# A change to a kernel

A Trainium2 kernel in raw Bass. Each change is traced through the code before it is run; then its result is given, and at the end why.

## The inputs

From the reference program:

~~~python
kernel_name = 'mk_decoder_postln_d1_seqx_r8_6a964c'
~~~

The reference program's inputs, by name, type and shape:

~~~text
x: float32 [4, 256, 256]
fside_BxS2xS2_0: float32 [4, 256, 256]
ctx_1024: float32 [4, 256, 128]
L0_attn_Lambda_unconstrained_re: float32 [32]
L0_attn_Lambda_im: float32 [32]
L0_attn_B_re: float32 [32, 256]
L0_attn_B_im: float32 [32, 256]
L0_attn_C_re: float32 [256, 32]
L0_attn_C_im: float32 [256, 32]
L0_attn_D: float32 [256]
L0_attn_log_Delta: float32 [64]
L0_ffn_gate_up_proj: float32 [8, 352, 256]
L0_ffn_down_proj: float32 [8, 256, 176]
L0_ffn_router_w: float32 [8, 256]
~~~

## The kernel

This version passes the check below. Parts that the changes do not touch are left out, as marked.

~~~python
from contextlib import ExitStack
import math
import concourse.bass as bass
from concourse import mybir
F32 = mybir.dt.float32
F32R = mybir.dt.float32r
BF16 = mybir.dt.bfloat16
I32 = mybir.dt.int32
U32 = mybir.dt.uint32
ALU = mybir.AluOpType
ACT = mybir.ActivationFunctionType
AX = mybir.AxisListType
P = 128
B = 4
S = 256
D = 256
TT = S // P
DC = D // P
# ... lines 19 to 21 left out
E = 8
H = 176
GU = 2 * H
EH = E * H
HC = EH // P
GUW = E + E * GU
SLOTS = TT * E
BANKS = 3
# ... lines 30 to 40 left out
assert EH % P == 0 and TT * E + GU <= 512
def decoder_block(nc, x, xT, wT, dwT, bT, c1, c2, params, d_rows, guT, dpT, out):
    with ExitStack() as ctx:
        def sb(name, shape, dt=F32):
            return ctx.enter_context(nc.sbuf_tensor(name, shape, dt))
        def sem(name):
            return ctx.enter_context(nc.semaphore(name))
        ps_gu = ctx.enter_context(nc.psum_tensor("ps_gu", [P, BANKS, 512], F32))
# ... lines 49 to 53 left out
        u_tok = sb("u_tok", [P, TT, D])
        u_feat = sb("u_feat", [P, DC, S])
        w_feat = sb("w_feat", [P, DC, 2 * I2])
        dw_feat = sb("dw_feat", [P, D])
        bt = sb("bt", [P, DC, P])
        c1_raw, c2_raw = sb("c1_raw", [P, D]), sb("c2_raw", [P, D])
        cw1, cw2 = sb("cw1", [P, D]), sb("cw2", [P, D])
        d_raw, d_plus1 = sb("d_raw", [P, D]), sb("d_plus1", [P, D])
# ... lines 62 to 64 left out
        dp_raw = sb("dp_raw", [P, HC, D])
        dp_hi, dp_lo = sb("dp_hi", [P, HC, D], F32R), sb("dp_lo", [P, HC, D], F32R)
        ident, ones = sb("ident", [P, P]), sb("ones", [P, P])
        times = sb("times", [P, S])
        expert_no = sb("expert_no", [P, E])
# ... lines 70 to 80 left out
        u_res = sb("u_res", [P, TT, D])
        s1, x1 = sb("s1", [P, TT, D]), sb("x1", [P, TT, D])
# ... lines 83 to 88 left out
        xq_r, wq_r = sb("xq_r", [P, TT, D]), sb("wq_r", [P, 2, D])
# ... lines 90 to 95 left out
        as2, dws2 = sb("as2", [P, S]), sb("dws2", [P, D])
        qmax2, qsc2, qinv2 = sb("qmax2", [P, 4]), sb("qsc2", [P, 4]), sb("qinv2", [P, 4])
        aq_r, dq_r = sb("aq_r", [P, TT, I2]), sb("dq_r", [P, DC, I2])
        aq, dq = sb("aq", [P, S], BF16), sb("dq", [P, D], BF16)
        diag2 = sb("diag2", [P, 2, P])
        scale_rows2 = sb("scale_rows2", [P, D])
# ... lines 102 to 113 stand in the diff
        hid_hi, hid_lo = sb("hid_hi", [P, HC, P], F32R), sb("hid_lo", [P, HC, P], F32R)
        s3, y3 = sb("s3", [P, D]), sb("y3", [P, TT, D])
        st3, mv3, rs3 = sb("st3", [P, 6]), sb("mv3", [P, 2]), sb("rs3", [P, 2])
        l_par, l_bt, l_c, l_d, l_gu, l_dp = (sem(n) for n in ("l_par", "l_bt", "l_c", "l_d", "l_gu", "l_dp"))
        l_uf, l_ut, l_w, l_dw = (sem(n) for n in ("l_uf", "l_ut", "l_w", "l_dw"))
        consts_ready, cw_ready, weights_hi, weights_lo = (
            sem(n) for n in ("consts_ready", "cw_ready", "weights_hi", "weights_lo"))
        delta_ready, ln_ready, decay_log_ready, decay_ready, cycles_ready, trig_ready, table_ready = (
            sem(n) for n in ("delta_ready", "ln_ready", "decay_log_ready", "decay_ready", "cycles_ready",
                             "trig_ready", "table_ready"))
        dve_chain, act_chain, pool_chain = sem("dve_chain"), sem("act_chain"), sem("pool_chain")
        guh_ready = sem("guh_ready")
        (p_done, z_ready, zc_ready, zs_ready, y_done, ures_ready, var1_ready, rstd1_ready, x1_ready, x1T_done,
         w_max_done, ratio_ready, smooth_ready, xs_ready, ws_ready, xsT_done, wsT_done, qsc_ready, diag_ready,
         xqr_ready, wqr_ready, xqT_done, wqT_done, xq_ready, wq_ready, h_done, rows_done, rows_ready,
# ... lines 129 to 142 stand in the diff
        moe_done, moe_read, var3_ready, rstd3_ready, y3_ready = (
            sem(n) for n in ("moe_done", "moe_read", "var3_ready", "rstd3_ready", "y3_ready"))
        stored = [sem("stored0"), sem("stored1")]
        NG = len(GROUPS)
        def first(b):
            return isinstance(b, int) and b == 0
# ... lines 149 to 196 left out
        def _(pe):
# ... lines 198 to 201 left out
            def gate_up(b, k):
                t, e = divmod(k, E)
                if k == 0:
                    pe.wait_ge(x2hi_ready, b + 1)
                    pe.wait_ge(x2lo_ready, b + 1)
                    if first(b):
                        pe.wait_ge(weights_hi, 1)
                        pe.wait_ge(weights_lo, 2)
                if k >= BANKS:
                    pe.wait_ge(hid_ready, b * SLOTS + k - BANKS + 1)
                lo = 0 if k == 0 else E
                for c in range(DC):
                    tok, col = slice(t * P, (t + 1) * P), slice(lo + e * GU, E + (e + 1) * GU)
                    last = split_matmul(ps_gu[:, k % BANKS, lo:E + GU], x2_hi[:, c, tok], x2_lo[:, c, tok],
                                        gu_hi[:, c, col], gu_lo[:, c, col], c == 0, c == DC - 1)
                if k == 0:
                    for c in range(DC):
                        tok = slice(P, TT * P)
                        last = split_matmul(ps_gu[:, 0, E + GU:E + GU + E], x2_hi[:, c, tok], x2_lo[:, c, tok],
                                            gu_hi[:, c, 0:E], gu_lo[:, c, 0:E], c == 0, c == DC - 1)
                last.then_inc(gu_done, 1)
            def hid_transpose(b, t, g):
                lo, hi = GROUPS[g]
                pe.wait_ge(hid_ready, b * SLOTS + t * E + EXPERTS_OF_GROUP[g])
# ... lines 226 to 232 left out
            def down(b, t, g):
# ... lines 234 to 237 left out
                for c in range(lo, hi):
                    last = split_matmul(ps_out[:, 0:D], hid_hi[:, c], hid_lo[:, c], dp_hi[:, c], dp_lo[:, c],
# ... lines 240 to 248 left out
            def row_broadcast(dst, dg, done):
                for i in range(2):
                    last = pe.matmul(dst[:, i * P:(i + 1) * P], ones[:], dg[:, i], start=True, stop=True)
                last.then_inc(done, 1)
            def state_in(b):
                pe.wait_ge(l_uf, 16 * (b + 1))
                for c in range(DC):
                    last = pe.matmul(ps_s[:, 0:S], bt[:, c], u_feat[:, c], start=(c == 0), stop=(c == DC - 1))
                last.then_inc(p_done, 1)
            def state_out(b):
                pe.wait_ge(zc_ready, b + 1)
                pe.wait_ge(zs_ready, b + 1)
                for t in range(TT):
                    pe.matmul(ps_s[:, t * D:(t + 1) * D], zc[:, t * P:(t + 1) * P], cw1[:], start=True, stop=False)
                    last = pe.matmul(ps_s[:, t * D:(t + 1) * D], zs[:, t * P:(t + 1) * P], cw2[:],
                                     start=False, stop=True)
                last.then_inc(y_done, 1)
            def x1_transpose(b):
                pe.wait_ge(x1_ready, b + 1)
                transpose_to(ps_s, blocks(x1, TT, DC), x1T_done)
            def smooth_transpose(b):
                pe.wait_ge(xs_ready, b + 1)
                transpose_to(ps_b, blocks(xs, DC, TT), xsT_done)
                pe.wait_ge(ws_ready, b + 1)
                transpose_to(ps_a, blocks(ws, DC, 2), wsT_done)
            def quant_transpose(b):
                pe.wait_ge(xqr_ready, b + 1)
                transpose_to(ps_b, blocks(xq_r, TT, DC), xqT_done)
                pe.wait_ge(wqr_ready, b + 1)
                transpose_to(ps_a, blocks(wq_r, 2, DC), wqT_done)
            def expert_in(b):
# ... lines 280 to 288 left out
            def smooth2_transpose(b):
                pe.wait_ge(as2_ready, b + 1)
                transpose_to(ps_a, [as2[:, t * P:(t + 1) * P] for t in range(TT)], as2T_done)
                transpose_to(ps_b, [dws2[:, c * P:(c + 1) * P] for c in range(DC)], dws2T_done)
            def quant2_transpose(b):
                pe.wait_ge(aqr_ready, b + 1)
                transpose_to(ps_a, [aq_r[:, t] for t in range(TT)], aqT_done)
                pe.wait_ge(dqr_ready, b + 1)
                transpose_to(ps_b, [dq_r[:, c] for c in range(DC)], dqT_done)
            def expert_out(b):
                pe.wait_ge(aq_ready, b + 1)
                pe.wait_ge(dq_ready, b + 1)
                for t in range(TT):
                    last = pe.matmul(ps_a[:, t * D:(t + 1) * D], aq[:, t * P:(t + 1) * P], dq[:],
                                     start=True, stop=True)
                last.then_inc(out2_done, 1)
                pe.wait_ge(diag2_ready, b + 1)
                row_broadcast(ps_b, diag2, rows2_done)
            def x2_transpose(b):
# ... lines 308 to 355 stand in the diff
                    down(m, 1, 1)
# ... lines 357 to 362 stand in the diff
            pe.wait_ge(consts_ready, 1)
            state_in(0)
# ... lines 365 to 370 stand in the diff
            body(B - 2, B - 1, None)
            body(B - 1, None, None)
        @block.scalar
        def _(act):
            steps = [0]
            def then(ins):
                steps[0] += 1
                ins.then_inc(act_chain, 1)
                act.wait_ge(act_chain, steps[0])
            def silu(b, k):
                act.wait_ge(gu_done, b * SLOTS + k + 1)
                act.activation(sil[:, k % BANKS], ps_gu[:, k % BANKS, E:E + H], ACT.Silu).then_inc(sil_ready, 1)
            def hid_hi_copy(b, t, g):
                lo, hi = GROUPS[g]
                act.wait_ge(hidT_done, b * TT * NG + t * NG + g + 1)
                act.activation(hid_hi[:, lo:hi], ps_tr[:, 0:(hi - lo) * P].rearrange("p (c m) -> p c m", m=P),
                               ACT.Copy).then_inc(hid_hi_ready, 1)
            def smooth_x(b):
                act.wait_ge(smooth_ready, b + 1)
                for c in range(DC):
                    last = act.activation(xs[:, c], ps_s[:, c * S:(c + 1) * S], ACT.Copy,
                                          scale=smooth[:, 1, c:c + 1])
                last.then_inc(xs_ready, 1)
            def smooth_w(b):
                for c in range(DC):
                    last = act.activation(ws[:, c], w_feat[:, c], ACT.Copy, scale=smooth[:, 0, c:c + 1])
                last.then_inc(ws_ready, 1)
            def quant_x(b):
                act.wait_ge(qsc_ready, b + 1)
                for t in range(TT):
                    last = act.activation(xq_r[:, t], ps_b[:, t * D:(t + 1) * D], ACT.Identity,
                                          scale=qinv[:, t:t + 1], bias=round_bias[:])
                last.then_inc(xqr_ready, 1)
            def unround(b):
                act.wait_ge(xqT_done, b + 1)
                act.activation(xq[:], ps_b[:].rearrange("p (c s) -> p c s", c=DC), ACT.Identity,
                               bias=unround_bias[:]).then_inc(xq_ready, 1)
                act.wait_ge(wqT_done, b + 1)
                act.activation(wq[:], ps_a[:].rearrange("p (c s) -> p c s", c=DC), ACT.Identity,
                               bias=unround_bias[:]).then_inc(wq_ready, 1)
            def rows_copy(b):
                act.wait_ge(rows_done, b + 1)
                act.activation(scale_rows[:], ps_a[:, 0:S], ACT.Copy).then_inc(rows_ready, 1)
            def expert_silu(b):
                act.wait_ge(gate_ready, b + 1)
                act.activation(sgate[:], gate[:], ACT.Silu).then_inc(sgate_ready, 1)
            def quant_a(b):
                act.wait_ge(qsc2_ready, b + 1)
                for t in range(TT):
                    last = act.activation(aq_r[:, t], ps_a[:, t * I2:(t + 1) * I2], ACT.Identity,
                                          scale=qinv2[:, t:t + 1], bias=round_bias[:])
                last.then_inc(aqr_ready, 1)
            def unround2(b):
                act.wait_ge(aqT_done, b + 1)
                act.activation(aq[:], ps_a[:, 0:S], ACT.Identity, bias=unround_bias[:]).then_inc(aq_ready, 1)
                act.wait_ge(dqT_done, b + 1)
                act.activation(dq[:], ps_b[:, 0:D], ACT.Identity, bias=unround_bias[:]).then_inc(dq_ready, 1)
            def rows2_copy(b):
                act.wait_ge(rows2_done, b + 1)
                act.activation(scale_rows2[:], ps_b[:, 0:D], ACT.Copy).then_inc(rows2_ready, 1)
            def x2_hi_copy(b):
                act.wait_ge(x2T_done, b + 1)
                if not first(b):
                    act.wait_ge(gu_done, b * SLOTS)
                act.activation(x2_hi[:], ps_b[:].rearrange("p (c s) -> p c s", c=DC),
                               ACT.Copy).then_inc(x2hi_ready, 1)
            def gap_tanh(b):
# ... lines 438 to 470 stand in the diff
                if b is not None:
                    x2_hi_copy(b)
                if m is not None:
# ... lines 474 to 482 stand in the diff
            act.activation(sv[:, 2:3], sv[:, 1:2], ACT.Ln, bias=1.0).then_inc(ln_ready, 1)
            act.wait_ge(cycles_ready, 1)
            act.activation(cos_t[:], cyc[:, 5], ACT.Sin, scale=TWO_PI)
            act.activation(sin_t[:], cyc[:, 4], ACT.Sin, scale=TWO_PI).then_inc(trig_ready, 1)
            act.wait_ge(l_gu, 16)
            for c in range(DC):
                act.activation(gu_hi[:, c], gu_raw[:, c], ACT.Copy).then_inc(guh_ready, 1)
            smooth_x(0)
            smooth_w(0)
            act.wait_ge(l_dp, 16)
            act.activation(dp_hi[:], dp_raw[:], ACT.Copy).then_inc(weights_hi, 1)
            quant_x(0)
            unround(0)
            rows_copy(0)
            expert_silu(0)
# ... lines 498 to 507 stand in the diff
            body(B - 1, None, None)
        @block.gpsimd
        def _(pool):
            steps = [0]
            def then(ins):
                steps[0] += 1
                ins.then_inc(pool_chain, 1)
                pool.wait_ge(pool_chain, steps[0])
# ... lines 516 to 518 left out
            def residual(b):
                pool.wait_ge(l_ut, 16 * (b + 1))
                if not first(b):
# ... lines 522 to 528 left out
            def rstd(n, var_ready, mv, rs, ready):
                pool.wait_ge(var_ready, n)
                then(pool.tensor_tensor(rs[:, 0], mv[:, :, 1], ln_eps[:], ALU.add))
                pool.tensor_tensor(rs[:, 1], rs[:, 0], minus_half[:], ALU.pow).then_inc(ready, 1)
            def smoothing(b):
                pool.wait_ge(ratio_ready, b + 1)
                for i in range(2):
                    last = pool.tensor_tensor(smooth[:, i], ratio[:], half_pair[:, i], ALU.pow)
                last.then_inc(smooth_ready, 1)
            def smoothing2(b):
                pool.wait_ge(ratio2_ready, b + 1)
                for i in range(2):
                    last = pool.tensor_tensor(smooth2[:, i:i + 1], ratio2[:], half_pair[:, i, 0:1], ALU.pow)
                last.then_inc(smooth2_ready, 1)
            def diagonals(n, sc_ready, sc, dg, ready):
                pool.wait_ge(sc_ready, n)
# ... lines 545 to 550 stand in the diff
                    pool.wait_ge(moe_read, TT * b)
                pool.tensor_tensor(x2_res[:], x2[:], ones[:, 0:1].broadcast_to([P, TT, D]),
                                   ALU.mult).then_inc(x2res_ready, 1)
            def rstd_out(b, t):
                pool.wait_ge(var3_ready, b * TT + t + 1)
                then(pool.tensor_tensor(rs3[:, 0:1], mv3[:, 1:2], ln_eps[:, 0:1], ALU.add))
                pool.tensor_tensor(rs3[:, 1:2], rs3[:, 0:1], minus_half[:, 0:1], ALU.pow).then_inc(rstd3_ready, 1)
            def body(m, b, s):
# ... lines 559 to 562 left out
                if s is not None:
                    zs_product(s)
                if b is not None:
                    smoothing2(b)
                if s is not None:
# ... lines 568 to 579 stand in the diff
                    keep_x2(b)
            pool.memset(euler[:], EULER)
            pool.memset(minus_half[:], -0.5)
            pool.memset(ln_eps[:], LN_EPS)
            pool.memset(half_pair[:, 0], 0.5)
# ... lines 585 to 587 left out
            then(pool.memset(ones[:], 1.0))
# ... lines 589 to 595 left out
            pool.iota(expert_no[:], [[1, E]], base=0, channel_multiplier=0, allow_small_or_imprecise_dtypes=True)
# ... lines 597 to 605 left out
            then(pool.tensor_scalar(d_plus1[:], d_raw[:], 1.0, 1.0, ALU.mult, ALU.add))
            pool.wait_ge(l_c, 32)
            pool.tensor_scalar(cw1[:], c1_raw[:], signs[:, 0:1], 1.0, ALU.mult, ALU.mult)
            pool.tensor_scalar(cw2[:], c2_raw[:], -2.0, 1.0, ALU.mult, ALU.mult).then_inc(cw_ready, 1)
            residual(0)
            zs_product(0)
            rstd(1, var1_ready, mv1, rs1, rstd1_ready)
# ... lines 613 to 618 stand in the diff
            down_lo(0, 3)
            zs_product(1)
            down_lo(3, 5)
            smoothing2(0)
# ... lines 623 to 631 stand in the diff
                body(b - 1, b, b + 1)
                restart()
            body(B - 2, B - 1, None)
            body(B - 1, None, None)
        @block.vector
        def _(dve):
            steps = [0]
            def then(ins):
                steps[0] += 1
                ins.then_inc(dve_chain, 1)
                dve.wait_ge(dve_chain, steps[0])
# ... lines 643 to 645 left out
            def hidden(b, k):
                t, e = divmod(k, E)
                dve.wait_ge(sil_ready, b * SLOTS + k + 1)
# ... lines 649 to 651 left out
                dve.scalar_tensor_tensor(hid[:, e * H:(e + 1) * H], sil[:, k % BANKS], combine[:, t, e:e + 1],
                                         ps_gu[:, k % BANKS, E + H:E + GU], ALU.mult, ALU.mult).then_inc(hid_ready, 1)
            def hid_lo_sub(b, t, g):
                lo, hi = GROUPS[g]
                dve.wait_ge(hid_hi_ready, b * TT * NG + t * NG + g + 1)
                dve.tensor_tensor(hid_lo[:, lo:hi], ps_tr[:, 0:(hi - lo) * P].rearrange("p (c m) -> p c m", m=P),
                                  hid_hi[:, lo:hi], ALU.subtract).then_inc(hid_lo_ready, 1)
            def moe_sum(b, t):
                dve.wait_ge(moe_done, b * TT + t + 1)
                dve.wait_ge(x2res_ready, b + 1)
                ins = dve.tensor_tensor(s3[:], ps_out[:, 0:D], x2_res[:, t], ALU.add)
# ... lines 663 to 666 left out
            def moe_norm(b, t):
                dve.wait_ge(rstd3_ready, b * TT + t + 1)
                if not first(b):
                    dve.wait_ge(stored[t], 16 * b)
                dve.tensor_scalar(y3[:, t], s3[:], mv3[:, 0:1], rs3[:, 1:2], ALU.subtract,
                                  ALU.mult).then_inc(y3_ready, 1)
            def weight_max(b):
                dve.wait_ge(l_w, 16 * (b + 1))
                dve.tensor_reduce(amax_w[:, 0:DC], w_feat[:], AX.X, ALU.max, apply_absolute_value=True)
            def weight_max2(b):
                dve.wait_ge(l_dw, 16 * (b + 1))
                then(dve.tensor_reduce(amax_w[:, DC:DC + 1], dw_feat[:], AX.X, ALU.max, apply_absolute_value=True))
                then(dve.tensor_scalar(amax_w[:], amax_w[:], Q_EPS, None, ALU.max))
                then(dve.reciprocal(rec_w[:], amax_w[:]))
            def state_scan(b):
                dve.wait_ge(p_done, b + 1)
                then(dve.tensor_tensor(v_in[:], ps_s[:, 0:S], table[:], ALU.mult))
                if not first(b):
                    dve.wait_ge(zs_ready, b)
                dve.tensor_tensor_scan(z[:], sv[:, 7:8].broadcast_to([P, S]), v_in[:], 0.0, ALU.mult,
                                       ALU.add).then_inc(z_ready, 1)
# ... lines 688 to 695 left out
                last.then_inc(ready, 1)
            def state_sum(b):
                dve.wait_ge(y_done, b + 1)
                dve.wait_ge(ures_ready, b + 1)
                then(dve.tensor_tensor(s1[:], ps_s[:].rearrange("p (t d) -> p t d", t=TT), u_res[:], ALU.add))
# ... lines 701 to 706 stand in the diff
                last.then_inc(x1_ready, 1)
            def smooth_ratio(b):
                dve.wait_ge(x1T_done, b + 1)
                then(dve.tensor_reduce(amax_x[:], ps_s[:].rearrange("p (c s) -> p c s", c=DC), AX.X, ALU.max,
                                       apply_absolute_value=True))
                then(dve.scalar_tensor_tensor(ratio[:], amax_x[:], Q_EPS, rec_w[:, 0:DC], ALU.max, ALU.mult))
                dve.tensor_scalar(ratio[:], ratio[:], Q_EPS * Q_EPS, None, ALU.max).then_inc(ratio_ready, 1)
            def quant_scales(b):
# ... lines 715 to 722 left out
            def quant_w(b):
                dve.wait_ge(qsc_ready, b + 1)
                for h in range(2):
                    last = dve.tensor_scalar(wq_r[:, h], ps_a[:, h * D:(h + 1) * D], qinv[:, 2 + h:3 + h], ROUND,
                                             ALU.mult, ALU.add)
                last.then_inc(wqr_ready, 1)
            def gate_up_scale(b):
                dve.wait_ge(h_done, b + 1)
                dve.wait_ge(rows_ready, b + 1)
                dve.scalar_tensor_tensor(gate[:], ps_b[:, 0:S], qsc[:, 2:3], scale_rows[:], ALU.mult,
                                         ALU.mult).then_inc(gate_ready, 1)
                then(dve.scalar_tensor_tensor(up[:], ps_b[:, S:2 * S], qsc[:, 3:4], scale_rows[:], ALU.mult,
                                              ALU.mult))
            def expert_act(b):
                dve.wait_ge(sgate_ready, b + 1)
                then(dve.tensor_tensor(act2[:], sgate[:], up[:], ALU.mult))
                then(dve.tensor_reduce(amax_a[:], act2[:], AX.X, ALU.max, apply_absolute_value=True))
                then(dve.scalar_tensor_tensor(ratio2[:], amax_a[:], Q_EPS, rec_w[:, DC:DC + 1], ALU.max, ALU.mult))
                dve.tensor_scalar(ratio2[:], ratio2[:], Q_EPS * Q_EPS, None, ALU.max).then_inc(ratio2_ready, 1)
            def smooth2_both(b):
                dve.wait_ge(smooth2_ready, b + 1)
                dve.tensor_scalar(as2[:], act2[:], smooth2[:, 1:2], None, ALU.mult)
                dve.tensor_scalar(dws2[:], dw_feat[:], smooth2[:, 0:1], None, ALU.mult).then_inc(as2_ready, 1)
            def quant_scales2(b):
# ... lines 747 to 750 left out
                then(dve.tensor_reduce(qmax2[:, 2:4], ps_b[:, 0:D].rearrange("p (t d) -> p t d", t=2), AX.X,
# ... lines 752 to 755 left out
                for c in range(DC):
                    last = dve.tensor_scalar(dq_r[:, c], ps_b[:, c * I2:(c + 1) * I2], qinv2[:, 2 + c:3 + c],
                                             ROUND, ALU.mult, ALU.add)
                last.then_inc(dqr_ready, 1)
            def expert_sum(b):
                dve.wait_ge(out2_done, b + 1)
                dve.wait_ge(rows2_ready, b + 1)
                for t in range(TT):
# ... lines 764 to 770 stand in the diff
            def x2_norm(b):
                dve.wait_ge(rstd2_ready, b + 1)
                if not first(b):
                    dve.wait_ge(x2res_ready, b)
                for t in range(TT):
                    last = dve.tensor_scalar(x2[:, t], s2[:, t], mv2[:, t, 0:1], rs2[:, 1, t:t + 1],
                                             ALU.subtract, ALU.mult)
                last.then_inc(x2_ready, 1)
            def x2_lo_sub(b):
                dve.wait_ge(x2hi_ready, b + 1)
                dve.tensor_tensor(x2_lo[:], ps_b[:].rearrange("p (c s) -> p c s", c=DC), x2_hi[:],
# ... lines 782 to 789 stand in the diff
                dve.tensor_tensor(gap[:], top[:, :, 0], top[:, :, 1], ALU.subtract).then_inc(gap_ready, 1)
                for t in range(TT):
# ... lines 792 to 852 stand in the diff
                if b is not None:
                    x2_lo_sub(b)
# ... lines 855 to 868 stand in the diff
            def tables():
                x_re, lam_im = par[:, 0:1], par[:, 1:2]
                delta, decay = column(3), column(7)
                dve.wait_ge(delta_ready, 1)
                then(dve.tensor_scalar(column(8), lam_im, delta, 1.0 / (2 * math.pi), ALU.mult, ALU.mult))
                then(dve.tensor_scalar(column(9), column(8), ROUND, ROUND, ALU.add, ALU.subtract))
                then(dve.tensor_tensor(column(10), column(8), column(9), ALU.subtract))
                then(dve.tensor_scalar(column(11), column(10), ROUND13, ROUND13, ALU.add, ALU.subtract))
                then(dve.tensor_tensor(column(12), column(10), column(11), ALU.subtract))
                dve.wait_ge(consts_ready, 1)
                then(dve.tensor_scalar(cyc[:, 0], times[:], column(11), None, ALU.mult))
                then(dve.tensor_scalar(cyc[:, 1], cyc[:, 0], ROUND, ROUND, ALU.add, ALU.subtract))
                then(dve.tensor_tensor(cyc[:, 2], cyc[:, 0], cyc[:, 1], ALU.subtract))
                then(dve.scalar_tensor_tensor(cyc[:, 3], times[:], column(12), cyc[:, 2], ALU.mult, ALU.add))
                dve.tensor_scalar(cyc[:, 0], cyc[:, 3], ROUND, ROUND, ALU.add, ALU.subtract)
                then(dve.tensor_scalar(cyc[:, 1], cyc[:, 3], 0.25, None, ALU.add))
                dve.tensor_tensor(cyc[:, 4], cyc[:, 3], cyc[:, 0], ALU.subtract)
                then(dve.tensor_scalar(cyc[:, 2], cyc[:, 1], ROUND, ROUND, ALU.add, ALU.subtract))
                dve.tensor_tensor(cyc[:, 5], cyc[:, 1], cyc[:, 2], ALU.subtract).then_inc(cycles_ready, 1)
                dve.wait_ge(ln_ready, 1)
                then(dve.tensor_scalar(column(4), x_re, 0.0, column(2), ALU.max, ALU.add))
                then(dve.tensor_scalar(column(5), column(4), SSM_EPS, NEG_BIAS, ALU.add, ALU.add))
                dve.tensor_scalar(column(6), column(5), delta, -1.0, ALU.mult, ALU.mult).then_inc(decay_log_ready, 1)
                then(dve.tensor_tensor(column(13), lam_im, lam_im, ALU.mult))
                then(dve.scalar_tensor_tensor(column(14), column(5), column(5), column(13), ALU.mult, ALU.add))
# ... lines 894 to 901 left out
                dve.tensor_scalar(column(20), column(18), c_1, column(16), ALU.mult, ALU.subtract)
                then(dve.tensor_scalar(column(21), column(19), c_1, column(17), ALU.mult, ALU.subtract))
                dve.scalar_tensor_tensor(column(22), column(19), s_1, column(20), ALU.mult, ALU.add)
                then(dve.scalar_tensor_tensor(column(23), column(18), s_1, column(21), ALU.mult, ALU.subtract))
                dve.tensor_tensor(column(24), column(22), signs[:, 1:2], ALU.mult)
                then(dve.tensor_tensor(column(25), column(22), signs[:, 2:3], ALU.mult))
                dve.scalar_tensor_tensor(column(26), column(23), signs[:, 2:3], column(24), ALU.mult, ALU.add)
                then(dve.scalar_tensor_tensor(column(27), column(23), signs[:, 1:2], column(25), ALU.mult,
                                              ALU.subtract))
                then(dve.tensor_scalar(table_t[:], cos_t[:], column(26), None, ALU.mult))
                then(dve.scalar_tensor_tensor(table[:], sin_t[:], column(27), table_t[:], ALU.mult, ALU.add))
            def gate_up_lo(i):
# ... lines 914 to 916 left out
                return dve.tensor_tensor(gu_lo[:, c, cols], gu_raw[:, c, cols], gu_hi[:, c, cols], ALU.subtract)
            tables()
            weight_max(0)
            weight_max2(0)
            state_scan(0)
            gate_up_lo(0)
            state_sum(0)
            x1_norm(0)
            smooth_ratio(0)
            gate_up_lo(1)
            quant_scales(0)
            quant_w(0)
            weight_max(1)
            state_scan(1)
# ... lines 931 to 949 stand in the diff
                restart()
            body(B - 2, B - 1, None)
            body(B - 1, None, None)
def kernel(x, fside_BxS2xS2_0, ctx_1024, L0_attn_Lambda_unconstrained_re, L0_attn_Lambda_im, L0_attn_B_re,
# ... lines 954 to 963 left out
    gate_up = np.asarray(L0_ffn_gate_up_proj).reshape(E * GU, D)
    arrays = {
# ... lines 966 to 974 left out
        "guT": np.concatenate([np.asarray(L0_ffn_router_w), gate_up], axis=0).T,
        "dpT": np.asarray(L0_ffn_down_proj).transpose(0, 2, 1).reshape(EH, D),
# ... lines 977 to 983 left out
    args["out"] = nc.dram_tensor("out", (B, S, D), F32, kind="ExternalOutput").ap()
# ... lines 985 to 987 left out
~~~

## The check

Each version is built for the chip and then run in the instruction-level simulator with its race detector on. The run must end, and the outputs must be finite and agree with the reference within bounds. A version can fail by a data race, a semaphore race, a deadlock, NaN or inf, wrong values, a read of memory that it has not written, or a refusal by the build. The simulator fills memory that was never written with NaN and refuses most reads of bytes that still belong to an earlier tile.

## Change 1, to the kernel above

~~~diff
--- before.py
+++ after.py
@@ -102,12 +102,12 @@
         y2, s2, x2 = sb("y2", [P, TT, D]), sb("s2", [P, TT, D]), sb("x2", [P, TT, D])
         st2, mv2, rs2 = sb("st2", [P, TT, 6]), sb("mv2", [P, TT, 2]), sb("rs2", [P, 2, TT])
         x2_hi, x2_lo = sb("x2_hi", [P, DC, S], F32R), sb("x2_lo", [P, DC, S], F32R)
-        x2_res = sb("x2_res", [P, TT, D])
+        x1_res, x2_res = sb("x1_res", [P, TT, D]), sb("x2_res", [P, TT, D])
         logits, top = sb("logits", [P, TT, E]), sb("top", [P, TT, 8])
         top_at, top_no = sb("top_at", [P, TT, 8], U32), sb("top_no", [P, TT, 2])
         gap, half_tanh = sb("gap", [P, TT]), sb("half_tanh", [P, TT])
-        share = sb("share", [P, 2, TT])
-        one_hot = sb("one_hot", [P, TT, E])
+        one_hot = sb("one_hot", [P, 2, TT, E])
+        both, apart = sb("both", [P, TT, E]), sb("apart", [P, TT, E])
         combine = sb("combine", [P, TT, E])
         sil = sb("sil", [P, BANKS, H])
         hid = sb("hid", [P, EH])
@@ -129,14 +129,14 @@
          gate_ready, sgate_ready, ratio2_ready, smooth2_ready, as2_ready, as2T_done, dws2T_done, qsc2_ready,
          diag2_ready, aqr_ready, dqr_ready, aqT_done, dqT_done, aq_ready, dq_ready, out2_done, rows2_done,
          rows2_ready, var2_ready, rstd2_ready, x2_ready, x2T_done, x2hi_ready, x2lo_ready, x2res_ready,
-         sum2_ready, gap_ready, tanh_ready) = (sem(n) for n in (
+         sum2_ready, x1res_ready, gap_ready, tanh_ready) = (sem(n) for n in (
              "p_done z_ready zc_ready zs_ready y_done ures_ready var1_ready rstd1_ready x1_ready x1T_done "
              "w_max_done ratio_ready smooth_ready xs_ready ws_ready xsT_done wsT_done qsc_ready diag_ready "
              "xqr_ready wqr_ready xqT_done wqT_done xq_ready wq_ready h_done rows_done rows_ready "
              "gate_ready sgate_ready ratio2_ready smooth2_ready as2_ready as2T_done dws2T_done qsc2_ready "
              "diag2_ready aqr_ready dqr_ready aqT_done dqT_done aq_ready dq_ready out2_done rows2_done "
              "rows2_ready var2_ready rstd2_ready x2_ready x2T_done x2hi_ready x2lo_ready x2res_ready "
-             "sum2_ready gap_ready tanh_ready").split())
+             "sum2_ready x1res_ready gap_ready tanh_ready").split())
         gu_done, sil_ready, hid_ready = sem("gu_done"), sem("sil_ready"), sem("hid_ready")
         hidT_done, hid_hi_ready, hid_lo_ready = (
             sem(n) for n in ("hidT_done", "hid_hi_ready", "hid_lo_ready"))
@@ -308,48 +308,39 @@
                 pe.wait_ge(x2_ready, b + 1)
                 transpose_to(ps_b, blocks(x2, TT, DC), x2T_done)
             def body(m, b, s):
-                for k in range(SLOTS):
+                for k in range(1, SLOTS):
                     if m is not None:
-                        if k > 0:
-                            gate_up(m, k)
-                        if k == 4:
-                            hid_transpose(m, 0, 0)
-                        if k == 7:
-                            hid_transpose(m, 0, 1)
-                        if k == 8:
-                            down(m, 0, 0)
-                        if k == 9:
-                            hid_transpose(m, 0, 2)
-                        if k == 10:
-                            down(m, 0, 1)
-                        if k == 12:
-                            down(m, 0, 2)
-                        if k == 15:
-                            down(m, 1, 0)
-                            hid_transpose(m, 1, 1)
-                    if b is not None:
-                        if k == 1:
-                            smooth_transpose(b)
-                        if k == 4:
-                            quant_transpose(b)
-                        if k == 5:
-                            expert_in(b)
-                        if k == 9:
-                            smooth2_transpose(b)
-                        if k == 11:
-                            quant2_transpose(b)
+                        gate_up(m, k)
+                    if s is not None and k == 1:
+                        state_in(s)
+                    if b is not None and k == 2:
+                        quant_transpose(b)
+                    if b is not None and k == 4:
+                        expert_in(b)
+                    if m is not None and k == 4:
+                        hid_transpose(m, 0, 0)
+                    if s is not None and k == 5:
+                        state_out(s)
+                    if m is not None and k == 7:
+                        hid_transpose(m, 0, 1)
+                        down(m, 0, 0)
+                    if b is not None and k == 8:
+                        smooth2_transpose(b)
+                    if m is not None and k == 9:
+                        hid_transpose(m, 0, 2)
+                        down(m, 0, 1)
+                    if b is not None and k == 10:
+                        quant2_transpose(b)
                     if m is not None and k == 11:
                         hid_transpose(m, 1, 0)
-                    if b is not None:
-                        if k == 12:
-                            expert_out(b)
-                        if k == 15 and s is not None:
-                            x1_transpose(s)
-                    if s is not None:
-                        if k == 2:
-                            state_in(s)
-                        if k == 6:
-                            state_out(s)
+                        down(m, 0, 2)
+                    if b is not None and k == 11:
+                        expert_out(b)
+                    if s is not None and k == 12:
+                        x1_transpose(s)
+                    if m is not None and k == 15:
+                        down(m, 1, 0)
+                        hid_transpose(m, 1, 1)
                 if b is not None:
                     x2_transpose(b)
                 if m is not None:
@@ -357,6 +348,8 @@
                     hid_transpose(m, 1, 2)
                 if b is not None:
                     gate_up(b, 0)
+                if s is not None:
+                    smooth_transpose(s)
                 if m is not None:
                     down(m, 1, 2)
             pe.wait_ge(l_bt, 16)
@@ -365,6 +358,7 @@
             pe.wait_ge(cw_ready, 1)
             state_out(0)
             x1_transpose(0)
+            smooth_transpose(0)
             body(None, 0, 1)
             with pe.Fori(1, B - 1) as b:
                 body(b - 1, b, b + 1)
@@ -438,33 +432,35 @@
                 act.wait_ge(gap_ready, b + 1)
                 act.activation(half_tanh[:], gap[:], ACT.Tanh, scale=0.5).then_inc(tanh_ready, 1)
             def body(m, b, s):
-                for k in range(SLOTS):
+                for k in range(1, SLOTS):
                     if m is not None:
-                        if k > 0:
-                            silu(m, k - 1)
-                        if k == 5:
-                            hid_hi_copy(m, 0, 0)
-                        if k == 8:
-                            hid_hi_copy(m, 0, 1)
-                        if k == 10:
-                            hid_hi_copy(m, 0, 2)
-                    if b is not None:
-                        if k == 3:
-                            quant_x(b)
-                        if k == 5:
-                            unround(b)
-                        if k == 6:
-                            rows_copy(b)
-                        if k == 7:
-                            expert_silu(b)
-                        if k == 11:
-                            quant_a(b)
-                        if k == 12:
-                            unround2(b)
+                        silu(m, k - 1)
+                    if b is not None and k == 1:
+                        quant_x(b)
+                    if b is not None and k == 3:
+                        unround(b)
+                    if m is not None and k == 5:
+                        hid_hi_copy(m, 0, 0)
+                    if b is not None and k == 5:
+                        rows_copy(b)
+                    if b is not None and k == 6:
+                        expert_silu(b)
+                    if m is not None and k == 8:
+                        hid_hi_copy(m, 0, 1)
+                    if b is not None and k == 9:
+                        quant_a(b)
+                    if m is not None and k == 10:
+                        hid_hi_copy(m, 0, 2)
+                    if b is not None and k == 11:
+                        unround2(b)
                     if m is not None and k == 12:
                         hid_hi_copy(m, 1, 0)
-                    if b is not None and k == 13:
+                    if b is not None and k == 12:
                         rows2_copy(b)
+                    if s is not None and k == 14:
+                        smooth_x(s)
+                    if s is not None and k == 15:
+                        smooth_w(s)
                 if m is not None:
                     silu(m, SLOTS - 1)
                     hid_hi_copy(m, 1, 1)
@@ -474,9 +470,6 @@
                     hid_hi_copy(m, 1, 2)
                 if b is not None:
                     gap_tanh(b)
-                if s is not None:
-                    smooth_x(s)
-                    smooth_w(s)
             act.wait_ge(l_par, 16)
             then(act.activation(sv[:, 0:1], par[:, 0:1], ACT.Abs))
             then(act.activation(sv[:, 1:2], sv[:, 0:1], ACT.Exp, scale=-1.0))
@@ -498,10 +491,10 @@
             quant_a(0)
             unround2(0)
             rows2_copy(0)
+            smooth_x(1)
+            smooth_w(1)
             x2_hi_copy(0)
             gap_tanh(0)
-            smooth_x(1)
-            smooth_w(1)
             with act.Fori(1, B - 1) as b:
                 body(b - 1, b, b + 1)
             body(B - 2, B - 1, None)
@@ -545,6 +538,12 @@
                 for i in range(2):
                     last = pool.tensor_tensor(dg[:, i], ident[:], sc[:, i:i + 1].broadcast_to([P, P]), ALU.mult)
                 last.then_inc(ready, 1)
+            def keep_x1(b):
+                pool.wait_ge(x1_ready, b + 1)
+                if not first(b):
+                    pool.wait_ge(sum2_ready, b)
+                pool.tensor_tensor(x1_res[:], x1[:], ones[:, 0:1].broadcast_to([P, TT, D]),
+                                   ALU.mult).then_inc(x1res_ready, 1)
             def keep_x2(b):
                 pool.wait_ge(x2_ready, b + 1)
                 if not first(b):
@@ -568,12 +567,14 @@
                     rstd(s + 1, var1_ready, mv1, rs1, rstd1_ready)
                 if b is not None:
                     diagonals(b + 1, qsc2_ready, qsc2[:, 2:4], diag2, diag2_ready)
+                if s is not None:
+                    smoothing(s)
                 if m is not None:
                     rstd_out(m, 0)
                 if b is not None:
                     rstd(b + 1, var2_ready, mv2, rs2, rstd2_ready)
                 if s is not None:
-                    smoothing(s)
+                    keep_x1(s)
                 if m is not None:
                     rstd_out(m, 1)
                 if b is not None:
@@ -613,6 +614,7 @@
             def down_lo(lo, hi):
                 return pool.tensor_tensor(dp_lo[:, lo:hi], dp_raw[:, lo:hi], dp_hi[:, lo:hi], ALU.subtract)
             smoothing(0)
+            keep_x1(0)
             residual(1)
             diagonals(1, qsc_ready, qsc[:, 0:2], diag, diag_ready)
             pool.wait_ge(weights_hi, 1)
@@ -623,9 +625,10 @@
             rstd(2, var1_ready, mv1, rs1, rstd1_ready)
             diagonals(1, qsc2_ready, qsc2[:, 2:4], diag2, diag2_ready)
             down_lo(5, 8)
+            smoothing(1)
             rstd(1, var2_ready, mv2, rs2, rstd2_ready)
             down_lo(8, HC).then_inc(weights_lo, 1)
-            smoothing(1)
+            keep_x1(1)
             keep_x2(0)
             restart()
             with pool.Fori(1, B - 1) as b:
@@ -701,6 +704,8 @@
                 statistics(s1, st1, mv1, var1_ready)
             def x1_norm(b):
                 dve.wait_ge(rstd1_ready, b + 1)
+                if not first(b):
+                    dve.wait_ge(x1res_ready, b)
                 for t in range(TT):
                     last = dve.tensor_scalar(x1[:, t], s1[:, t], mv1[:, t, 0:1], rs1[:, 1, t:t + 1],
                                              ALU.subtract, ALU.mult)
@@ -764,7 +769,8 @@
                     last = dve.scalar_tensor_tensor(y2[:, t], ps_a[:, t * D:(t + 1) * D], qsc2[:, t:t + 1],
                                                     scale_rows2[:], ALU.mult, ALU.mult)
                 then(last)
-                dve.tensor_tensor(s2[:], y2[:], x1[:], ALU.add).then_inc(sum2_ready, 1)
+                dve.wait_ge(x1res_ready, b + 1)
+                dve.tensor_tensor(s2[:], y2[:], x1_res[:], ALU.add).then_inc(sum2_ready, 1)
             def expert_statistics(b):
                 dve.wait_ge(sum2_ready, b + 1)
                 statistics(s2, st2, mv2, var2_ready)
@@ -782,8 +788,8 @@
                                   ALU.subtract).then_inc(x2lo_ready, 1)
             def route_top(b):
                 dve.wait_ge(gu_done, b * SLOTS + 1)
-                dve.tensor_copy(logits[:, 0], ps_gu[:, 0, 0:E])
-                then(dve.tensor_copy(logits[:, 1], ps_gu[:, 0, E + GU:E + GU + E]))
+                found = ps_gu[:].rearrange("p b n -> p (b n)")[:, 0:TT * (E + GU)]
+                then(dve.tensor_copy(logits[:], found.rearrange("p (t n) -> p t n", t=TT)[:, :, 0:E]))
                 for t in range(TT):
                     last = dve.max(top[:, t], logits[:, t])
                 then(last)
@@ -792,61 +798,61 @@
                     last = dve.max_index(top_at[:, t], top[:, t], logits[:, t])
                 then(last)
                 then(dve.tensor_copy(top_no[:], top_at[:, :, 0:2]))
+                for i in range(2):
+                    for t in range(TT):
+                        last = dve.tensor_scalar(one_hot[:, i, t], expert_no[:], top_no[:, t, i:i + 1], 0.5,
+                                                 ALU.is_equal, ALU.mult)
+                then(last)
+                dve.tensor_tensor(both[:], one_hot[:, 0], one_hot[:, 1], ALU.add)
+                then(dve.tensor_tensor(apart[:], one_hot[:, 0], one_hot[:, 1], ALU.subtract))
             def route_shares(b):
                 dve.wait_ge(tanh_ready, b + 1)
-                dve.tensor_scalar(share[:, 0], half_tanh[:], 0.5, 0.5, ALU.mult, ALU.add)
-                then(dve.tensor_scalar(share[:, 1], half_tanh[:], -0.5, 0.5, ALU.mult, ALU.add))
-                for t in range(TT):
-                    dve.tensor_scalar(combine[:, t], expert_no[:], top_no[:, t, 0:1], share[:, 0, t:t + 1],
-                                      ALU.is_equal, ALU.mult)
-                    last = dve.tensor_scalar(one_hot[:, t], expert_no[:], top_no[:, t, 1:2],
-                                             share[:, 1, t:t + 1], ALU.is_equal, ALU.mult)
+                for t in range(TT):
+                    last = dve.scalar_tensor_tensor(combine[:, t], apart[:, t], half_tanh[:, t:t + 1], both[:, t],
+                                                    ALU.mult, ALU.add)
                 then(last)
-                then(dve.tensor_tensor(combine[:], combine[:], one_hot[:], ALU.add))
             def body(m, b, s):
-                for k in range(SLOTS):
+                for k in range(1, SLOTS):
                     if m is not None:
-                        if k > 0:
-                            hidden(m, k - 1)
-                        if k == 5:
-                            hid_lo_sub(m, 0, 0)
-                        if k == 8:
-                            hid_lo_sub(m, 0, 1)
-                        if k == 10:
-                            hid_lo_sub(m, 0, 2)
-                        if k == 13:
-                            hid_lo_sub(m, 1, 0)
-                            moe_sum(m, 0)
-                    if b is not None:
-                        if k == 2:
-                            quant_scales(b)
-                        if k == 3:
-                            quant_w(b)
-                        if k == 6:
-                            gate_up_scale(b)
-                        if k == 7:
-                            expert_act(b)
-                        if k == 8:
-                            smooth2_both(b)
-                        if k == 10:
-                            quant_scales2(b)
-                        if k == 13:
-                            expert_sum(b)
-                        if k == 14:
-                            expert_statistics(b)
-                    if s is not None:
-                        if k == 4:
-                            state_scan(s)
-                        if k == 5:
-                            weight_max(s)
-                        if k == 8:
-                            state_sum(s)
-                        if k == 12:
-                            weight_max2(s)
-                        if k == 14:
-                            x1_norm(s)
+                        hidden(m, k - 1)
+                    if b is not None and k == 1:
+                        quant_w(b)
+                    if s is not None and k == 3:
+                        state_scan(s)
+                    if s is not None and k == 4:
+                        weight_max(s)
+                    if m is not None and k == 5:
+                        hid_lo_sub(m, 0, 0)
+                    if b is not None and k == 5:
+                        gate_up_scale(b)
+                    if b is not None and k == 6:
+                        expert_act(b)
+                    if b is not None and k == 7:
+                        smooth2_both(b)
+                    if s is not None and k == 7:
+                        state_sum(s)
+                    if m is not None and k == 8:
+                        hid_lo_sub(m, 0, 1)
+                    if b is not None and k == 9:
+                        quant_scales2(b)
+                    if m is not None and k == 10:
+                        hid_lo_sub(m, 0, 2)
+                    if s is not None and k == 10:
+                        x1_norm(s)
+                    if s is not None and k == 11:
+                        weight_max2(s)
+                    if m is not None and k == 12:
+                        hid_lo_sub(m, 1, 0)
+                    if b is not None and k == 12:
+                        expert_sum(b)
+                    if b is not None and k == 13:
+                        expert_statistics(b)
+                    if s is not None and k == 13:
+                        smooth_ratio(s)
                     if b is not None and k == 14:
                         x2_norm(b)
+                    if m is not None and k == 14:
+                        moe_sum(m, 0)
                 if m is not None:
                     hid_lo_sub(m, 1, 1)
                     hidden(m, SLOTS - 1)
@@ -855,14 +861,14 @@
                 if m is not None:
                     moe_norm(m, 0)
                     hid_lo_sub(m, 1, 2)
-                if s is not None:
-                    smooth_ratio(s)
                 if b is not None:
                     route_top(b)
-                if b is not None:
                     route_shares(b)
                 if m is not None:
                     moe_sum(m, 1)
+                if s is not None:
+                    quant_scales(s)
+                if m is not None:
                     moe_norm(m, 1)
             def column(i):
                 return sv[:, i:i + 1]
@@ -931,19 +937,20 @@
             gate_up_scale(0)
             expert_act(0)
             smooth2_both(0)
+            quant_scales2(0)
             state_sum(1)
-            quant_scales2(0)
             gate_up_lo(2)
             weight_max2(1)
+            x1_norm(1)
             expert_sum(0)
             expert_statistics(0)
-            x1_norm(1)
+            smooth_ratio(1)
             x2_norm(0)
             gate_up_lo(3).then_inc(weights_lo, 1)
             x2_lo_sub(0)
-            smooth_ratio(1)
             route_top(0)
             route_shares(0)
+            quant_scales(1)
             restart()
             with dve.Fori(1, B - 1) as b:
                 body(b - 1, b, b + 1)
~~~

### Trace

1. The hunks, in order.
- Buffers: `x1_res`, `both`, `apart` are new, `one_hot` grows to [P,2,TT,E], `share` goes.
- Semaphores: `x1res_ready` joins both name lists.
- PE body: loop `range(1, SLOTS)`; state, quant and expert stages move up; `smooth_transpose(s)` goes to the end of the body. PE prologue: `smooth_transpose(0)` is added.
- ACT body: stages move up; `smooth_x(s)` is at k=14 and `smooth_w(s)` at k=15. ACT prologue: both for batch 1 precede `x2_hi_copy(0)`.
- Pool: `keep_x1` is new; `smoothing(s)` now precedes `rstd_out(m, 0)`; `keep_x1(s)` takes its old place. Prologue follows suit.
- DVE: `x1_norm` waits `x1res_ready`; `expert_sum` reads `x1_res`; `route_top` reads PSUM through one view and builds `both` and `apart`; `route_shares` is shorter; body and prologue are reordered.

2. Router view. E + GU = 360, so `found` spans flat columns 0:720, and `[:, :, 0:E]` picks 0:8 and 360:368. Both lie in bank 0. `gate_up(b, 0)` writes token block 1's logits at `E + GU:E + GU + E` = 360:368, the same columns. One PSUM input, SBUF output on VectorE: legal.

3. Router arithmetic. With e0, e1 as equality masks, `one_hot` holds 0.5·e. `both` = 0.5(e0+e1) and `apart` = 0.5(e0−e1). Then `apart*half_tanh + both` equals e0(0.5+0.5h) + e1(0.5−0.5h), the old shares. The last `one_hot` write passes through `then(last)` before being read. `both` is issued before the `then` on `apart`, and `route_shares` comes after a wait on `tanh_ready`. Does that wait cover `both`? `gap_ready` was raised earlier, so not by itself, but `then(apart)` is the later completion on a FIFO engine. This is a possible weakness at most.

4. `x1_res` lifetime. `keep_x1(b)` waits `x1_ready, b + 1` and, past batch 0, `sum2_ready, b`, so batch b−1's sum has read it. `x1_norm(b)` waits `x1res_ready, b` before overwriting `x1`; `expert_sum` waits `x1res_ready, b + 1`. For b=1 these are 1, 1 and 2. The x1 transpose of b−1 was read off by `smooth_ratio(b-1)`, earlier on DVE after `x1T_done`. Buffer reuse closes. GpSimd touches SBUF only.

5. PSUM reuse by `smooth_transpose(s)` at the end of the body. It writes `ps_b` and `ps_a`. `gate_up(b, 0)` just before waits `x2hi_ready` and `x2lo_ready`, so `ps_b` has been read by both engines. `ps_a` was last read by `expert_sum(b)`, ahead of `x2_ready`, for which `x2_transpose(b)` waited. `state_in(s)` at k=1 writes `ps_s`, whose reader `smooth_x(b)` finished before `xs_ready, b + 1`, already waited for. Closed.

6. Prologue order, `body(None, 0, 1)` on PE. `state_in(1)` k=1, `quant_transpose(0)` k=2, `expert_in(0)` k=4, `state_out(1)` k=5, `smooth2_transpose(0)` k=8, `quant2_transpose(0)` k=10, `expert_out(0)` k=11, `x1_transpose(1)` k=12. DVE runs `quant_scales2(0)`, `state_sum(1)`, `x1_norm(1)`, `expert_sum(0)`, `expert_statistics(0)`, `smooth_ratio(1)`, `x2_norm(0)`. Pool serves `rstd(2, var1_ready...)`, `diagonals` for qsc2, `smoothing(1)`, `rstd(1, var2_ready...)`. Each Pool wait is met by a DVE step that precedes the DVE wait on its result: `ratio_ready` reaches 2 before `x2_norm(0)`. No cycle here, because m is None and no `rstd_out` intervenes.

7. First loop trip, `body(0, 1, 2)`: PE and the MoE side. `hid_transpose(0,0,0)` at PE k=4 feeds ACT k=5 and DVE k=5; `down(m,0,0)` at PE k=7 needs only those. `hid_transpose(m,1,0)` at PE k=11 feeds ACT k=12 and then `hid_lo_sub(m, 1, 0)` at DVE k=12. The relative order of transposes and downs is the old one. `gate_up(m, k)` waits for hidden k−3, issued by DVE at trip k−2. Consistent.

8. First loop trip, the Pool order against the DVE order. Printed Pool sequence: `diagonals(b + 1, qsc2_ready...)`, `smoothing(s)`, `rstd_out(m, 0)`, `rstd(b + 1, var2_ready, mv2, rs2, rstd2_ready)`, `keep_x1(s)`, `rstd_out(m, 1)`. `smoothing(2)` waits `ratio_ready, 3`, given by `smooth_ratio(2)` at DVE k=13: fine. Next, `rstd_out(0, 0)` does `pool.wait_ge(var3_ready, 0*TT + 0 + 1)`, that is ≥ 1.
Who raises it? It stands for the variance of `s3`, whose only printed writer is `moe_sum`: `ins = dve.tensor_tensor(s3[:], ...)`. The lines with the increment (663 to 666) are left out, but statistics of `s3` cannot precede its first write, and no earlier `moe_sum` exists.

9. Where is `moe_sum(0, 0)` now? At DVE k=14:
`if b is not None and k == 14: x2_norm(b)`
`if m is not None and k == 14: moe_sum(m, 0)`.
So `x2_norm(1)` comes first. It does `dve.wait_ge(rstd2_ready, b + 1)`, that is ≥ 2. The prologue's `rstd(1, var2_ready, ...)` gave 1. The second increment comes from `rstd(2, var2_ready, ...)` in the Pool body, behind `rstd_out(0, 0)`. Pool blocks on `var3_ready` ≥ 1; DVE blocks on `rstd2_ready` ≥ 2. Each holds the increment that the other needs.

10. Can anything break the cycle? Each engine's stream issues in program order, and a wait holds what follows it. In the old code `moe_sum(m, 0)` stood at DVE k=13, ahead of `x2_norm(b)` at k=14, so Pool's `rstd_out(m, 0)` was served first. The move from 13 to 14 put it behind, while Pool kept `rstd_out(m, 0)` ahead of the second rstd. No initial credit exists on `var3_ready`: the prologue has no `moe_sum`. The cycle stands on every schedule.

11. The rest of the body. With DVE stopped at k=14, hidden(0, 13) has been issued but hidden(0, 14) has not, and PE then blocks at its `x2_transpose(1)` or sooner. `smooth_w(2)` after `smooth_x(2)` on ACT is harmless.

12. Weighing. The router view, the share algebra, the `x1_res` handshake and PSUM reuse close; the `both` completion is at most a possible race. The crossed waits of steps 8 and 9 are certain on the first loop trip. The forecast is a deadlock between the Pool and VectorE streams.

Verdict before the run: it deadlocks (chance of passing: 3 in 100).

### Result

The version deadlocked.

~~~text
DeadlockException: Deadlock detected!
simulate(): machine quiescent with 34 timeline(s) still parked — deadlock:
  core 0 I-1219: parked on SemWait { wait: SyncWait { sync_type: semaphore, id: 185, ant_name: Some("hidT_done"), wait_mode: sem_ge_reg, wait_value: None, wait_reg: Some("Activation_tmp_1216") }, receive_overhead_ns: 8 }
  core 0 I-1482: parked on SemWait { wait: SyncWait { sync_type: semaphore, id: 190, ant_name: Some("var3_ready"), wait_mode: sem_ge_reg, wait_value: None, wait_reg: Some("Pool_tmp_1479") }, receive_overhead_ns: 35 }
  core 0 I-1939: parked on SemWait { wait: SyncWait { sync_type: semaphore, id: 172, ant_name: Some("rstd2_ready"), wait_mode: sem_ge_reg, wait_value: None, wait_reg: Some("DVE_tmp_1779") }, receive_overhead_ns: 11 }
  core 0 I-485: parked on SemWait { wait: SyncWait { sync_type: semaphore, id: 189, ant_name: Some("moe_read"), wait_mode: sem_ge_reg, wait_value: None, wait_reg: Some("PE_tmp_482") }, receive_overhead_ns: 29 }
[cut]
~~~

## Trying a fix

Steps 8 and 9 found it: Pool is parked on `var3_ready`, VectorE on `rstd2_ready`. The PE park on `moe_read` also needs `moe_sum(m, 0)`. With Pool's order as it is, that call must precede `x2_norm(b)` at k == 14; swapping the calls leaves Pool's order alone.

~~~diff
--- before.py
+++ after.py
@@ -850,8 +850,8 @@
                     if s is not None and k == 13:
                         smooth_ratio(s)
+                    if m is not None and k == 14:
+                        moe_sum(m, 0)
                     if b is not None and k == 14:
                         x2_norm(b)
-                    if m is not None and k == 14:
-                        moe_sum(m, 0)
                 if m is not None:
                     hid_lo_sub(m, 1, 1)
~~~

`moe_sum(m, 0)` needs `moe_done` from `down(m, 0, 2)` at PE k=11 and `x2res_ready` from the previous body or prologue, so it runs before `x2_norm(b)` waits. Pool can then pass `rstd_out(m, 0)` and serve the second rstd, and PE can pass its k=15 down. No count or buffer changes. The residual risk is a race or later crossed wait in left-out lines that the deadlock hid. Chance of passing: 89 in 100.

The patched version passed the check.

The run confirms that swapping the two calls ends the deadlock; the patched version was not run on a chip. It cures the fault. It gives up the change's order at k == 14: `x2_norm(b)` now also waits behind `moe_done`. Moving `moe_sum(m, 0)` back to k == 13 would also put it first. The claims about `moe_read`, and about `down(m, 0, 2)` giving `moe_done`, rest on left-out lines and are likely.

## Why change 1 failed

The rule comes from the code: each engine's stream stops at an unmet wait, so two streams must not each hold, behind such a wait, the increment that the other needs.

Before the change, Pool also had `rstd_out(m, 0)` ahead of its second rstd. What protected these lines was the place of `moe_sum(m, 0)` at k=13, ahead of `x2_norm(b)` at k=14. A chip (not run) would hang too: the Trainium skill's page on debugging hangs lists unsatisfiable semaphore waits as a cause.

The trace in hindsight. The forecast was right. Steps 8 and 9 decided it, and step 10 rightly names the move that set it off. Step 8 rested in part on left-out lines for the increment of `var3_ready`; the message shows Pool parked on that semaphore, though it prints no count, and the patched run bears the cause out. Step 11 left PE's stop open with "or sooner"; the message puts it at `moe_read`. Step 3's doubt about the completion of `both` is not settled by the deadlock. The patched version keeps those lines and the check raised no race there, which says nothing about a chip.

To carry over. When a change moves stages within one engine's stream, list for each partner engine the order in which it serves those stages, and check with real semaphore values on the first trip that no two streams, and no longer ring of streams, hold each other's increments.
